# A change to a kernel

A Trainium2 kernel in raw Bass. Each change is traced through the code before it is run; then its result is given, and at the end why.

## The inputs

From the reference program:

~~~python
kernel_name = 'mk_metaformer_d1_conv_nchw128_r2_27ddea'
_drawn_inputs = setup_inputs
def setup_inputs(seed: int=0):
    np.random.seed(seed)
    _w = jnp.asarray
    def _rec_inputs():
        import jax
        import jax.numpy as jnp
        _gk = jax.random.key(seed)
        x = -7.109e-05 + 0.9999 * jax.random.normal(jax.random.fold_in(_gk, 1), (8, 64, 128, 128), jnp.float32)
        return x
    x = _rec_inputs()
    def _L0_conv_setup():
        import jax, jax.numpy as jnp
        import numpy as np
        C = 64
        GROUPS = 8
        EPS = 1e-05
        key = jax.random.key(seed)
        ks = jax.random.split(key, 7)
        x = jax.random.normal(ks[0], (8, C, 128, 128), dtype=jnp.float32)
        gn_w = jax.random.normal(ks[1], (C,), dtype=jnp.float32) * 0.02 + 1.0
        gn_b = jax.random.normal(ks[2], (C,), dtype=jnp.float32) * 0.02
        w1 = jax.random.normal(ks[3], (C, C), dtype=jnp.float32) * (1.0 / np.sqrt(C))
        b1 = jax.random.normal(ks[4], (C,), dtype=jnp.float32) * 0.02
        w2 = jax.random.normal(ks[5], (C, C), dtype=jnp.float32) * (1.0 / np.sqrt(C))
        b2 = jax.random.normal(ks[6], (C,), dtype=jnp.float32) * 0.02
        return {'x': x, 'gn_w': gn_w, 'gn_b': gn_b, 'w1': w1, 'b1': b1, 'w2': w2, 'b2': b2}
    _L0_conv_all = _L0_conv_setup()
    _L0_conv_in = {k: v for k, v in _L0_conv_all.items() if k in ('gn_w', 'gn_b', 'w1', 'b1', 'w2', 'b2')}
    del _L0_conv_all
    def _L0_ffn_setup():
        import jax, jax.numpy as jnp
        import numpy as np
        B, S, D, E, H, O, K = (256, 1024, 64, 32, 256, 64, 8)
        key = jax.random.key(seed)
        k0, k1, k2, k3 = jax.random.split(key, 4)
        x = jax.random.normal(k0, (B, S, D), dtype=jnp.float32)
        gate_w = jax.random.normal(k1, (E, D), dtype=jnp.float32) * (1.0 / np.sqrt(D))
        gate_b = jnp.zeros((E,), dtype=jnp.float32)
        weight1 = jax.random.uniform(k2, (E, D + 1, H), dtype=jnp.float32, minval=-1.0, maxval=1.0) * (1.0 / np.sqrt(D + 1))
        weight2 = jax.random.uniform(k3, (E, H + 1, O), dtype=jnp.float32, minval=-1.0, maxval=1.0) * (1.0 / np.sqrt(H + 1))
        return {'x': x, 'gate_w': gate_w, 'gate_b': gate_b, 'weight1': weight1, 'weight2': weight2}
    _L0_ffn_all = _L0_ffn_setup()
    _L0_ffn_in = {k: v for k, v in _L0_ffn_all.items() if k in ('gate_w', 'gate_b', 'weight1', 'weight2')}
    del _L0_ffn_all
    return {'x': x, 'L0_conv_gn_w': _L0_conv_in['gn_w'], 'L0_conv_gn_b': _L0_conv_in['gn_b'], 'L0_conv_w1': _L0_conv_in['w1'], 'L0_conv_b1': _L0_conv_in['b1'], 'L0_conv_w2': _L0_conv_in['w2'], 'L0_conv_b2': _L0_conv_in['b2'], 'L0_ffn_gate_w': _L0_ffn_in['gate_w'], 'L0_ffn_gate_b': _L0_ffn_in['gate_b'], 'L0_ffn_weight1': _L0_ffn_in['weight1'], 'L0_ffn_weight2': _L0_ffn_in['weight2']}
def setup_inputs(seed=0):
    import zlib
    import numpy as np
    out = dict(_drawn_inputs(seed))
    spreads = {'L0_ffn_gate_b': (0.0, 0.8)}
    factors = {'L0_conv_gn_w': 7.238,
     'L0_conv_gn_b': 8.0,
     'L0_conv_b1': 21.524,
     'L0_conv_b2': 5.331,
     'L0_ffn_gate_w': 8.0,
     'L0_ffn_weight1': 8.0,
     'L0_ffn_weight2': 8.0}
    for name, (base, spread) in spreads.items():
        noise = np.random.default_rng([zlib.crc32(name.encode()), seed]).standard_normal(out[name].shape)
        drawn = base * np.exp(spread * noise) if base else spread * noise
        out[name] = jnp.asarray(drawn.astype(out[name].dtype))
    for name, factor in factors.items():
        out[name] = (out[name] * factor).astype(out[name].dtype)
    return out
~~~

## The kernel

This version passes the check below. Parts that the changes do not touch are left out, as marked.

~~~python
from contextlib import ExitStack
import concourse.bass as bass
from concourse import mybir
F32 = mybir.dt.float32
F32R = mybir.dt.float32r
U32 = mybir.dt.uint32
ALU = mybir.AluOpType
ACT = mybir.ActivationFunctionType
AX = mybir.AxisListType
P = 128
C = 64
HALVES = 2
NB = 8
PIX = 128 * 128
HW = PIX // HALVES
CH = 512
SUB = 256
NCH = HW // CH
GRP = 4
NG = NCH // GRP
NE = 32
K = 8
HID = 256
EPS_C = 1e-6
EPS = 1e-5
GN_GROUP = 8
GATHERS = K * NE // P
SHARED = 5
ORDER = (0, 5, 1, 6, 2, 7, 3, 4)
PIECES = 4
PIECE = HW // 2 // PIECES
CAND = PIECES * K
MRG = 2 * CAND + PIECES
STEPS = NCH + 1
L_AT = {1: (0, 1), 2: (2, 3), 3: (4, 5), 8: (6, 7)}
C_AT = {s: tuple(range(GRP * (s - 4), GRP * (s - 3))) for s in range(4, 8)}
S_AT = {9: (0, 1), 10: (2, 3, 4, 5), 11: (6, 7, 8, 9), 12: (10, 11, 12, 13), 13: (14, 15)}
ADD_AT = {10: (0, 1), 11: (2, 3), 12: (4, 5), 13: (6, 7), 14: (8,), 15: (9,), 16: (10, 11)}
LATE_ADD_AT = {0: 12, 1: 13, 2: 14, 3: 15}
MAX_AT, FIND_AT, EXP_AT = {1: 0, 4: 1, 6: 2, 8: 3}, {2: 0, 5: 1, 7: 2, 10: 3}, {3: 0, 6: 1, 8: 2, 11: 3}
SUMX_AT = {0: (0, 1), 1: (2,), 2: (3,)}
PAIR_AT, NORM_AT = (10, 12, 14), (8, 9, 10)
MEAN_AT, RSTD_AT, GN_AT, MERGE_AT = 3, 8, 13, 11
NL, NSPREAD = 2 * PIECES, 2 * NCH
def spreads(s, p1, tl):
    def of(t):
        return ([("L", k) for k in L_AT.get(t, ())] if tl else []) + \
               ([("C", k) for k in C_AT.get(t, ())] + [("S", k) for k in S_AT.get(t, ())] if p1 else [])
    return of(s), sum(len(of(t)) for t in range(s))
def spread_pairs(it):
    if isinstance(it, int):
        return ((it + 1) * NSPREAD if it < 1 else
                2 * NSPREAD + (NL + NSPREAD) * min(it - 1, 6) + NL * max(it - 7, 0)) // 2
    return NSPREAD + (NL + NSPREAD) // 2 * (it - 1)
def chunk_of(s):
    return GRP * (s % GRP) + s // GRP
def spread_at(it, kind, k, p1, tl):
    every = [job for s in range(STEPS) for job in spreads(s, p1, tl)[0]]
    i = every.index((kind, k))
    return i % 2, spread_pairs(it) + i // 2 + 1
def mk_metaformer_kernel(nc, x, gn_w, gn_b, w1T, b1, w2T, b2, gateT, gate_b, e_w1, e_w2, *outs):
    ctx = ExitStack()
    with ctx:
        def sb(name, shape, dt=F32):
            return ctx.enter_context(nc.sbuf_tensor(name, shape, dt))
        def bank(name):
            return ctx.enter_context(nc.psum_tensor(name, [P, CH], F32))
        def sem(name):
            return ctx.enter_context(nc.semaphore(name))
        xs = [sb(f"xs{i}", [P, HW]) for i in range(2)]
        us = [sb(f"us{i}", [P, HW]) for i in range(2)]
        lg = [sb(f"lg{i}", [P, HW // 2]) for i in range(2)]
# ... lines 73 to 77 left out
        ident = sb("ident", [P, P])
        stat_w = sb("stat_w", [P, 8, 32])
        spread = sb("spread", [P, 16 * 64], F32R)
        second = sb("second", [P, 1])
        gsel = sb("gsel", [P, P])
# ... lines 83 to 100 left out
        lnv, y0, ta, tb = (sb(n, [P, SUB]) for n in ("lnv", "y0", "ta", "tb"))
# ... lines 102 to 133 left out
        def batches(ap):
            return ap.rearrange("p (b g c) -> p b g c", b=NB, g=GATHERS)
# ... lines 136 to 139 left out
        ew1 = us[0][0:C + 1, :].rearrange("d (e n) -> d e n", e=NE)
        ew2 = xs[0][:, 0:NE * 2 * C].rearrange("p (e k o) -> p e k o", e=NE, k=2)
        eb2 = gbd[0:NE, :]
# ... lines 143 to 161 left out
        w_in, x_in = sem("w_in"), [sem(f"x_in{m}") for m in range(NG)]
        const_p, const_v, const_d, const_t = sem("const_p"), sem("const_v"), sem("const_d"), sem("const_t")
        sumx_done, mean_ready, mean_steps = sem("sumx_done"), sem("mean_ready"), sem("mean_steps")
# ... lines 165 to 172 left out
        sqx_done, grp_done = sem("sqx_done"), sem("grp_done")
# ... lines 174 to 184 left out
        ew_in, l1_done, gelu_done, l2_done = (sem(n) for n in ("ew_in", "l1_done", "gelu_done", "l2_done"))
        eo_ready, ob_done, diag_ready = (sem(n) for n in ("eo_ready", "ob_done", "diag_ready"))
        pxr_done, eq_ready, z_done, add_done, row_ready = (
            sem(n) for n in ("pxr_done", "eq_ready", "z_done", "add_done", "row_ready"))
        pex_done, ebias_ready = sem("pex_done"), sem("ebias_ready")
        pool_steps, const_steps = sem("pool_steps"), sem("const_steps")
        x_h = x.rearrange("b c (h m q n) -> b h c m q n", h=HALVES, m=GRP, q=NG)
        out_ts = [o.rearrange("b (h j p t) c -> b j p h (t c)", h=HALVES, j=NCH, p=P) for o in outs]
        out_rows = [o.rearrange("b p c -> (b p) c") for o in outs]
        def tensor_of(b):
            return max(b - SHARED + 1, 0)
        MEAN_STEPS, RSTD_STEPS, GN_STEPS, TAIL_STEPS = 1, 4, 7, 46
        CONST_P, CONST_V = 1, 1
        def chunk(buf, s):
            j = chunk_of(s)
            return buf[:, CH * j:CH * (j + 1)]
        def piece(buf, i):
            return buf[:, PIECE * i:PIECE * (i + 1)]
        def used(eng, it, kind, k, p1, tl):
            bank, count = spread_at(it, kind, k, p1, tl)
            eng.wait_ge(bc_used[bank], count)
        def first(jobs):
            return len(jobs) // 2 if len(jobs) >= 4 else 0
        def wait(eng, s, value):
            if not isinstance(value, int) or value > 0:
                eng.wait_ge(s, value)
        def hold(eng, cell):
            eng.tensor_tensor(cell, second[:, 0:1], second[:, 0:1], ALU.mult)
        class Steps:
            def __init__(self, eng, s, base):
                self.eng, self.sem, self.base, self.n = eng, s, base, 0
            def __call__(self, ins):
                self.n += 1
                ins.then_inc(self.sem, 1)
                self.eng.wait_ge(self.sem, self.base + self.n)
        def newton(link, v, y, a, eps):
            link(nc.vector.scalar_tensor_tensor(out=a, in0=v, scalar=eps, in1=y, op0=ALU.add, op1=ALU.mult))
            link(nc.vector.scalar_tensor_tensor(out=a, in0=a, scalar=-0.5, in1=y, op0=ALU.mult, op1=ALU.mult))
        block = ctx.enter_context(nc.Block())
        @block.sync
        def _(sp):
            def load(b, m, slot):
                for h in range(HALVES):
                    dst = xs[slot][C * h:C * h + C, :].rearrange("c (k q n) -> c k q n", k=GRP, q=NG)[:, :, m, :]
                    src = x_h[b, h, :, :, m, :] if isinstance(b, int) else \
                        x_h[bass.ds(b, 1), h, :, :, m, :].rearrange("a c m n -> (a c) m n")
                    sp.dma_start(dst, src).then_inc(x_in[m], 16)
            for m in range(NG):
                load(0, m, 0)
            for vec, src in enumerate((gn_w, gn_b, b1, b2)):
                for h in range(HALVES):
                    sp.dma_start(vecs[C * h:C * h + C, vec:vec + 1], src.rearrange("(c a) -> c a", a=1)).then_inc(w_in, 16)
            sp.dma_start(gate_bias[:], gate_b.rearrange("(e a) -> e a", a=1)).then_inc(w_in, 16)
            sp.wait_ge(const_d, 1)
            for h in range(HALVES):
                r = slice(C * h, C * h + C)
                sp.dma_start(w1bd[r, r], w1T).then_inc(w_in, 16)
                sp.dma_start(w2bd[r, r], w2T).then_inc(w_in, 16)
                sp.dma_start(gbd[r, NE * h:NE * h + NE], gateT).then_inc(w_in, 16)
            for m in range(NG):
                load(1, m, 1)
            def iteration(it, par, loads):
                for s in range(NCH + 1):
                    if s < NCH:
                        sp.wait_ge(tok_done, it * NCH + s + 1)
                        if isinstance(it, int):
                            q = tensor_of(it)
                            dst = out_ts[q][it if q == 0 else 0, chunk_of(s)]
                        else:
                            dst = out_ts[0][bass.ds(it, 1), chunk_of(s)].rearrange("a p h n -> (a p) h n")
                        sp.dma_start(dst, tok[s % 2][:].rearrange("p h t c -> p h (t c)")).then_inc(stored[s % 2], 16)
                    if loads and (s > GRP and s % GRP == 1 or s == NCH):
                        m = NG - 1 if s == NCH else s // GRP - 1
                        sp.wait_ge(grp_done, it * NG + m + 1)
                        load(it + 2, m, par)
            iteration(0, 0, True)
            with sp.Fori(0, 2) as i:
                iteration(2 * i + 1, 1, True)
                iteration(2 * i + 2, 0, True)
            iteration(5, 1, True)
            iteration(6, 0, False)
            sp.wait_ge(grp_done, 7 * NG)
            sp.dma_start(ew1, e_w1.rearrange("e d n -> d e n")).then_inc(ew_in, 16)
            for k in range(2):
                sp.dma_start(ew2[:, :, k, :], e_w2[:, k * P:(k + 1) * P, :].rearrange("e p o -> p e o")).then_inc(ew_in, 16)
            sp.dma_start(eb2, e_w2[:, HID, :]).then_inc(ew_in, 16)
            iteration(7, 1, False)
        @block.tensor
        def _(pe):
            def sub_sum(dst, src, s, sub, start):
                c, q = s % GRP, 2 * (s // GRP) + sub
                col = CH * chunk_of(s) if src.shape[-1] == HW else CH * (s % GRP)
                return pe.matmul(dst[32 * c:32 * c + 32], stat_w[:, q, :], src[:, col + SUB * sub:col + SUB * sub + SUB],
                                 start=start, stop=True, skip_group_check=True)
            def sum_group(dst, src, m, first):
                for sub in range(2):
                    for c in range(GRP):
                        mm = sub_sum(dst, src, GRP * m + c, sub, first and m == 0 and sub == 0)
                return mm
            def spread_chunk(dst, stat, j):
                c = j // GRP
                for sub in range(2):
                    w = 2 * C * (2 * (j % GRP) + sub)
                    mm = pe.matmul(dst[:, SUB * sub:SUB * sub + SUB], spread[32 * c:32 * c + 32, w:w + 2 * C],
                                   stat[32 * c:32 * c + 32, :], start=True, stop=True)
                return mm
            def iteration(it, par, p1, p2, tl):
                b, n, t = it, it + 1, it - 1
                nxt = 1 - par
                def spread_stat(job, i, s):
                    kind, k = job
                    if kind == "L" and k == 0:
                        pe.wait_ge(rstd2_ready, t + 1)
                    if kind == "C" and k == 0:
                        pe.wait_ge(mean_ready, n + 1)
                    if kind == "S" and k == 0:
                        pe.wait_ge(rstd_ready, n + 1)
                    wait(pe, bc_used[i % 2], spread_pairs(it) + i // 2)
                    if kind == "L":
                        for h in range(2):
                            j = 2 * k + h
                            c, w = j // GRP, 4 * C * (j % GRP)
                            mm = pe.matmul(bc[i % 2][:, SUB * h:SUB * h + SUB], spread[32 * c:32 * c + 32, w:w + 4 * C:2],
                                           rstd2_s[32 * c:32 * c + 32, :], start=True, stop=True)
                    else:
                        mm = spread_chunk(bc[i % 2], mean_s if kind == "C" else rstd_s, chunk_of(k))
                    mm.then_inc(bc_filled[i % 2], 1)
                def conv1(b, par, s):
                    if s == 0:
                        pe.wait_ge(w1n_ready, 2 * (b + 1))
                    wait(pe, h_done, NCH * b + s)
                    pe.matmul(pc[:], w1n[par][:], chunk(us[par], s), start=True, stop=True).then_inc(c_done, 1)
                def conv2(s):
                    pe.wait_ge(h_done, NCH * b + s + 1)
                    wait(pe, x1_done, NCH * b + s)
                    pe.matmul(pd[:], w2bd[:], hid[s % 2][:], start=True, stop=True).then_inc(d_done, 1)
                def logits_and_tokens(s):
                    pe.wait_ge(x1_done, NCH * b + s + 1)
                    wait(pe, lcopy_done, NCH * b + s)
                    col = CH * chunk_of(s)
                    for slot in range(2):
                        mm = pe.matmul(lgp[C * slot:C * slot + C], gcen[:],
                                       xs[par][:, col + SUB * slot:col + SUB * slot + SUB], start=True, stop=True)
                    mm.then_inc(e_done, 1)
                    wait(pe, tok_done, NCH * b + s)
                    for k in range(4):
                        mm = pe.transpose(pt[:, P * k:P * k + P], xs[par][:, col + k:col + CH:4], ident[:])
                    mm.then_inc(t_done, 1)
                for s in range(STEPS):
                    jobs, before = spreads(s, p1, tl)
                    jobs = [(job, before + i, s) for i, job in enumerate(jobs)]
                    if p2 and s + 1 < NCH:
                        conv1(b, par, s + 1)
                    if p1 and s == GN_AT + 2:
                        pe.wait_ge(gnred_ready, 2 * (n + 1))
                        pe.matmul(gn_p, gsel[:], gs[:], start=True, stop=True).then_inc(gnps_done, 1)
                    if tl and s == MERGE_AT + 1:
                        pe.wait_ge(top_ready, PIECES * (t + 1))
                        pe.wait_ge(expl_done, PIECES * (t + 1))
                        if p1:
                            pe.wait_ge(rstd_ready, n + 1)
                        for r in range(4):
                            mm = pe.matmul(mrg_p[:, MRG * r:MRG * r + MRG], ident[:, NE * r:NE * r + NE], cnd[:],
                                           start=True, stop=True)
                        mm.then_inc(mrg_done, 1)
                    for job in jobs[:first(jobs)]:
                        spread_stat(*job)
                    if p2 and s >= 1:
                        logits_and_tokens(s - 1)
                    if p2 and not p1 and s in PAIR_AT:
                        spread_pixels(PAIR_AT.index(s))
                    if not p1 and not p2 and s == 4:
                        pe.wait_ge(ew_in, 64)
                        pe.wait_ge(tok_done, NCH * NB)
                        for par in range(2):
                            mm = pe.matmul(pt[C * par:C * par + C, 0:NE], eb2, ident[0:NE, 0:NE], start=True, stop=True)
                        mm.then_inc(pex_done, 1)
                        pe.wait_ge(z_ready, 1)
                        pe.wait_ge(h_done, NCH * NB)
                        pool_rows(0, 6)
                    if p2 and s < NCH:
                        conv2(s)
# ... lines 367 to 384 left out
                    if p2 and (s > GRP and s % GRP == 1 or s == NCH):
                        m = NG - 1 if s == NCH else s // GRP - 1
                        pe.wait_ge(sqx_done, NCH * b + GRP * (m + 1))
                        sum_group(st2[:, SUB:2 * SUB], sqx[:].rearrange("p g n -> p (g n)"), m, False).then_inc(grp_done, 1)
                    if p1 and s in SUMX_AT:
                        if s == 0:
# ... lines 391 to 396 left out
                        if m == NG - 1:
                            mm.then_inc(sumx_done, 1)
            def pool_rows(b0, b1):
                for b in range(b0, b1):
                    for g in range(GATHERS):
                        mm = pe.matmul(pc[0:C, NE * b:NE * b + NE], zs[:, b, g, :], esel[:],
                                       start=(g == 0), stop=(g == GATHERS - 1))
                mm.then_inc(pool_done, 1)
            def spread_pixels(p):
                pe.wait_ge(diag_ready, p + 1)
                wait(pe, eq_ready, p - 1)
                pe.matmul(bc[p % 2][:], ones[:], diags[p], start=True, stop=True).then_inc(pxr_done, 1)
            pe.wait_ge(const_v, CONST_V)
            pe.wait_ge(w_in, 16 * 15)
            pe.matmul(pe_b[:, 0:C], cen[:], gbd[:], start=True, stop=True).then_inc(const_t, 1)
            pe.wait_ge(const_v, CONST_V + 1)
            iteration(-1, 1, True, False, False)
            iteration(0, 0, True, True, False)
            with pe.Fori(0, 3) as i:
                iteration(2 * i + 1, 1, True, True, True)
                iteration(2 * i + 2, 0, True, True, True)
            iteration(7, 1, False, True, True)
            iteration(8, 0, False, False, True)
            spread_pixels(3)
            pe.wait_ge(z_ready, 2)
            pool_rows(6, NB)
# ... lines 423 to 460 left out
        def _(act):
            def rsqrt_start(v, ln, y, eps, ln_done, y_ready, count):
                nc.scalar.activation(ln, v, ACT.Ln, bias=eps).then_inc(ln_done, 1)
                act.wait_ge(ln_done, count)
                nc.scalar.activation(y, ln, ACT.Exp, scale=-0.5).then_inc(y_ready, 1)
            def token_rsqrt(part, b0, b1):
                act.wait_ge(rvar_ready, part + 1)
                n = slice(GATHERS * b0, GATHERS * b1)
                rsqrt_start(tr[:, 1, n], tr[:, 3, n], tr[:, 2, n], 0.0, rln_done, ry_ready, part + 1)
            def iteration(it, par, p1, p2, tl):
                b, n, t = it, it + 1, it - 1
                nxt = 1 - par
                def relu(b, par, s):
                    act.wait_ge(c_done, NCH * b + s + 1)
                    wait(act, d_done, NCH * b + s - 1)
                    if s == 0:
                        act.wait_ge(w1n_ready, 2 * (b + 1))
                    nc.scalar.activation(hid[s % 2][:], pc[:], ACT.Relu, bias=b1n[:, par:par + 1]).then_inc(h_done, 1)
                def square_xc(k):
                    used(act, it, "C", k, p1, tl)
                    wait(act, sumsq_done, NG * n + k // GRP)
                    nc.scalar.activation(sqc[:, k % GRP, :], chunk(us[nxt], k), ACT.Square).then_inc(sqc_done, 1)
                def square_u(k):
                    used(act, it, "S", k, p1, tl)
                    wait(act, usq_done, NCH * n + k - 1)
                    if k == 0:
                        wait(act, gnred_ready, 2 * n)
                    nc.scalar.activation(junk[:, k % 2, :], chunk(us[nxt], k), ACT.Square,
                                         accum_out=gsq[:, k:k + 1]).then_inc(usq_done, 1)
                for s in range(STEPS):
                    def squares(at, late):
                        ks = C_AT.get(at, S_AT.get(at, ())) if p1 else ()
                        for k in ks[len(ks) // 2:] if late else ks[:len(ks) // 2]:
                            (square_xc if at in C_AT else square_u)(k)
# ... lines 495 to 497 left out
                    if p2 and s >= 1:
                        act.wait_ge(e_done, NCH * b + s)
                        j = chunk_of(s - 1)
                        nc.scalar.activation(lg[par][:, SUB * j:SUB * (j + 1)], lgp, ACT.Copy).then_inc(lcopy_done, 1)
                        act.wait_ge(t_done, NCH * b + s)
                        wait(act, stored[(s - 1) % 2], 16 * (8 * b + (s - 1) // 2))
                        nc.scalar.activation(tok[(s - 1) % 2][:].rearrange("p h t c -> p t h c"),
                                             pt[:].rearrange("p (t h c) -> p t h c", t=4, h=2), ACT.Copy).then_inc(tok_done, 1)
                    squares(s, False)
                    if tl and s == 0:
                        act.wait_ge(grp_done, NG * (t + 1))
                        nc.scalar.activation(ta[:], st2[:, 0:SUB], ACT.Square).then_inc(msq_done, 1)
                        act.wait_ge(var2_ready, t + 1)
                        rsqrt_start(v2[:], ta[:], y2[:], 0.0, ln2_done, y2_ready, t + 1)
                    if p1 and s == RSTD_AT:
                        act.wait_ge(sumsq_done, NG * (n + 1))
                        act.wait_ge(const_v, CONST_V)
                        nc.scalar.activation(lnv[:], st1[:, SUB:2 * SUB], ACT.Ln, bias=gt[:, 10:11]).then_inc(lnv_done, 1)
                        act.wait_ge(lnv_done, n + 1)
                        nc.scalar.activation(y0[:], lnv[:], ACT.Exp, scale=-0.5).then_inc(y0_ready, 1)
                    if tl and s in EXP_AT:
                        i = EXP_AT[s]
                        act.wait_ge(top_ready, PIECES * t + i + 1)
                        nc.scalar.activation(piece(lg[nxt], i), piece(lg[nxt], i), ACT.Exp, bias=nmax[:, i:i + 1],
                                             accum_out=cnd[:, 2 * CAND + i:2 * CAND + i + 1]).then_inc(expl_done, 1)
                    if p2 and not p1 and s == NORM_AT[1]:
                        token_rsqrt(0, 0, 6)
                    if tl and s == MERGE_AT + 2:
                        act.wait_ge(bias_ready, t + 1)
                        nc.scalar.activation(tval[:], fval[:], ACT.Exp, bias=gbm[:, 1:2]).then_inc(tval_done, 1)
                        nc.scalar.activation(dexp[:], cval[:, 0:4 * CAND:K], ACT.Exp, bias=gbm[:, 1:2]).then_inc(tval_done, 1)
                    if p1 and s == GN_AT + 2:
                        act.wait_ge(gnv_ready, n + 1)
                        rsqrt_start(gt[:, 3:4], gt[:, 8:9], gt[:, 4:5], 0.0, gnln_done, gny_ready, n + 1)
                    if p1 and s == NCH:
# ... lines 533 to 543 left out
            for i in range(4):
                act.wait_ge(l1_done, i + 1)
                nc.scalar.activation(hg[:, CH * i:CH * i + CH], h_banks[i][:], ACT.Gelu).then_inc(gelu_done, 1)
        @block.vector
        def _(dve):
            def iteration(it, par, p1, p2, tl):
                b, n, t = it, it + 1, it - 1
                nxt = 1 - par
                tail = Steps(dve, tail_steps, TAIL_STEPS * t if tl else 0)
                def pix(i):
                    return cnd[:, CAND + K * i:CAND + K * (i + 1)]
                def use_spread(job, i):
# ... lines 556 to 565 left out
                    else:
                        ins = nc.vector.tensor_tensor_reduce(chunk(us[nxt], k), chunk(us[nxt], k), stat, 1.0, 0.0,
                                                             ALU.mult, ALU.add, gsum[:, k:k + 1])
                    ins.then_inc(bc_used[i % 2], 1)
                for s in range(STEPS):
                    jobs, before = spreads(s, p1, tl)
                    jobs = [(job, before + i) for i, job in enumerate(jobs)]
                    if p1 and s == MEAN_AT:
                        link = Steps(dve, mean_steps, MEAN_STEPS * n)
                        dve.wait_ge(sumx_done, n + 1)
                        link(nc.vector.tensor_copy(hi[:], st1[:, 0:SUB]))
                        nc.vector.scalar_tensor_tensor(out=mean_s[:], in0=hi[:].bitcast(F32), scalar=second[:], in1=st1[:, 0:SUB],
                                                       op0=ALU.mult, op1=ALU.add).then_inc(mean_ready, 1)
                    if p1 and s == RSTD_AT + 1:
                        link = Steps(dve, rstd_steps, RSTD_STEPS * n)
# ... lines 581 to 584 left out
                        nc.vector.scalar_tensor_tensor(out=rstd_s[:], in0=hi[:].bitcast(F32), scalar=second[:], in1=tb[:],
                                                       op0=ALU.mult, op1=ALU.add).then_inc(rstd_ready, 1)
                    if p1 and s == GN_AT + 2:
                        link = Steps(dve, gn_steps, GN_STEPS * n)
# ... lines 589 to 648 left out
                    def pixels(half):
                        ks = slice(K // 2 * half, K // 2 * (half + 1))
                        onehot = onehots[p1]
                        shape = [NE, K // 2, 4 * CAND]
                        tail(nc.vector.tensor_tensor(onehot, iota[:].unsqueeze(1).broadcast_to(shape),
                                                     fposf[:, ks].unsqueeze(2).broadcast_to(shape), ALU.is_equal))
                        tail(nc.vector.tensor_tensor(onehot, onehot, cpix[:].unsqueeze(1).broadcast_to(shape), ALU.mult))
                        tail(nc.vector.tensor_reduce(pv[:, ks], onehot, AX.X, ALU.add))
# ... lines 657 to 695 left out
                    if tl and s == GN_AT + 2:
                        nc.vector.tensor_scalar(pv[:, K:2 * K], tval[:], gbm[:, 3:4], None, ALU.mult).then_inc(pv_ready, 1)
                    if p1 and s == GN_AT + 3:
                        if tl:
# ... lines 700 to 702 left out
                    if tl and s == STEPS - 1:
# ... lines 704 to 712 left out
                        tail(nc.vector.tensor_copy(tv_all[:, at, :], pvt[:, GATHERS:].unsqueeze(1)))
                        nc.vector.tensor_scalar(offs[:], offs[:], float(PIX), None, ALU.add).then_inc(idx_ready, 1)
                        assert tail.n == TAIL_STEPS, tail.n
            lns = Steps(dve, ln_steps, 0)
            def token_norm(part, b0, b1, stages=(0, 1, 2)):
                n0, n1 = GATHERS * b0, GATHERS * b1
                shape = [P, n1 - n0, C]
# ... lines 720 to 723 left out
                if 0 in stages:
                    dve.wait_ge(rows_in[part], 16 * GATHERS * (b1 - b0))
                    lns(nc.vector.tensor_reduce(mean, r, AX.X, ALU.add))
                    lns(nc.vector.tensor_scalar(mean, mean, 1.0 / C, None, ALU.mult))
                    lns(nc.vector.tensor_tensor(zz, r, mean.unsqueeze(2).broadcast_to(shape), ALU.subtract))
                if 1 in stages:
                    lns(nc.vector.tensor_tensor(q, zz, zz, ALU.mult))
                    lns(nc.vector.tensor_reduce(var, q, AX.X, ALU.add))
                    nc.vector.tensor_scalar(var, var, 1.0 / C, EPS, ALU.mult, ALU.add).then_inc(rvar_ready, 1)
                if 2 in stages:
                    dve.wait_ge(ry_ready, part + 1)
                    newton(lns, var, y, a, 0.0)
                    lns(nc.vector.scalar_tensor_tensor(out=rs, in0=a, scalar=1.5, in1=y, op0=ALU.add, op1=ALU.mult))
                    lns(nc.vector.tensor_tensor(ws, rs, tv_all[:, b0:b1].rearrange("p b g -> p (b g)"), ALU.mult))
                    nc.vector.tensor_tensor(zz, zz, ws.unsqueeze(2).broadcast_to(shape), ALU.mult).then_inc(z_ready, 1)
            def diagonals(p):
                pairs = px_all[:, 2 * p:2 * p + 2, :].rearrange("p b g -> p (b g)")
                shape = [P, 2 * GATHERS, P]
                nc.vector.tensor_tensor(diags[p].rearrange("p (n i) -> p n i", i=P), ident[:].unsqueeze(1).broadcast_to(shape),
                                        pairs.unsqueeze(2).broadcast_to(shape), ALU.mult).then_inc(diag_ready, 1)
            def equal_pixels(p):
                dve.wait_ge(pxr_done, p + 1)
                for i, b in enumerate((2 * p, 2 * p + 1)):
                    for f in range(GATHERS):
                        ins = nc.vector.tensor_scalar(eq[:, b, f, :], bc[p % 2][:, SUB * i:SUB * i + SUB],
                                                      px_all[:, b, f:f + 1], None, ALU.is_equal)
                ins.then_inc(eq_ready, 1)
                dve.wait_ge(eq_ready, p + 1)
            cv = Steps(dve, const_steps, 0)
# ... lines 753 to 756 left out
            for r in range(4):
                nc.vector.memset(rowoff[32 * r:32 * r + 32, :], float(SUB * (r // 2) + HW * (r % 2)))
            nc.vector.memset(offs[:], 0.0)
            nc.vector.memset(gt[:, 10:11], EPS_C)
            cv(nc.vector.memset(stat_w[:], 0.0))
            sw = stat_w[:].rearrange("p q m -> p (q m)")
            for h in range(HALVES):
                for d in range(2):
                    ins = nc.vector.memset(sw[C * h:C * h + C, h + 16 * d:h + 16 * d + 34 * 7 + 1:34], 1.0 / C)
            cv(ins)
            dve.wait_ge(const_p, CONST_P)
            nc.vector.tensor_copy(spread[:], lg[0][:, 0:1024])
            nc.vector.tensor_copy(rep[:].rearrange("e (k f) -> e k f", k=4),
                                  ident[0:NE, 0:NE].unsqueeze(1).broadcast_to([NE, 4, NE]))
            nc.vector.tensor_reduce(kmask[:], ident[:].rearrange("p (k e) -> p k e", k=4), AX.X, ALU.add)
            cv(nc.vector.tensor_reduce(esel[:], ident[:].rearrange("p (k e) -> p e k", k=4), AX.X, ALU.add))
            cv(nc.vector.memset(cen[:], 0.0))
            for h in range(HALVES):
                ins = nc.vector.memset(cen[C * h:C * h + C, C * h:C * h + C], 1.0 / C)
            cv(ins)
            nc.vector.tensor_tensor(cen[:], ident[:], cen[:], ALU.subtract).then_inc(const_v, 1)
            dve.wait_ge(w_in, 16 * 15)
            dve.wait_ge(const_t, 1)
            nc.vector.tensor_copy(gcen[:], pe_b[:, 0:C]).then_inc(const_v, 1)
            dve.wait_ge(const_v, CONST_V + 1)
            iteration(-1, 1, True, False, False)
            iteration(0, 0, True, True, False)
            with dve.Fori(0, 3) as i:
                iteration(2 * i + 1, 1, True, True, True)
                iteration(2 * i + 2, 0, True, True, True)
            iteration(7, 1, False, True, True)
            iteration(8, 0, False, False, True)
            diagonals(3)
            token_norm(1, 6, NB)
            dve.wait_ge(pool_done, 2)
# ... lines 792 to 799 left out
            for par in range(2):
                rows, shape = slice(C * par, C * par + C), [C, 4, NE // 2, NB]
                ins = nc.vector.tensor_tensor(
                    eot[rows].rearrange("o (b k e) -> o k e b", b=NB, k=4)[:, :, par:NE:2, :],
                    eb2t[rows, par:NE:2].unsqueeze(1).unsqueeze(3).broadcast_to(shape),
                    pd[rows, 0:NE // 2 * NB].rearrange("o (e b) -> o e b", b=NB).unsqueeze(1).broadcast_to(shape), ALU.add)
            ins.then_inc(eo_ready, 1)
            def contributions(i):
                b = ORDER[i]
                dve.wait_ge(ob_done, i + 1)
                shape = [P, GATHERS, C]
                nc.vector.tensor_tensor(zc[:, b], pe_b[:, C * b:C * b + C].unsqueeze(1).broadcast_to(shape),
                                        tv_all[:, b].unsqueeze(2).broadcast_to(shape), ALU.mult).then_inc(z_done, 1)
            dve.wait_ge(ob_done, NB)
            for i in range(NB):
                contributions(i)
            for i, b in enumerate(ORDER):
                dve.wait_ge(add_done, i + 1)
                rv = rows_all[:, b].rearrange("p g c -> p (g c)")
                col = GATHERS * C * (i // 2)
                nc.vector.tensor_tensor(rv, rv, add_banks[i % 2][:, col:col + GATHERS * C], ALU.add).then_inc(row_ready, 1)
        @block.gpsimd
        def _(pool):
            cp = Steps(pool, pool_steps, 0)
            nc.gpsimd.memset(ident[:], 0.0)
            nc.gpsimd.memset(gsel[:], 1.0 / (GN_GROUP * PIX))
            nc.gpsimd.memset(lg[0][:, 0:1024], 0.0)
            nc.gpsimd.memset(second[:], -1.0)
            nc.gpsimd.iota(iota[:], pattern=[[1, 4 * CAND]], base=0, channel_multiplier=0, allow_small_or_imprecise_dtypes=True)
            cp(nc.gpsimd.memset(lg[1][:, 0:1], 0.0))
            cp(nc.gpsimd.affine_select(out=ident[:], in_=ident[:], compare_op=ALU.not_equal, fill=1.0, base=0,
                                       pattern=[[-1, P]], channel_multiplier=1))
            for q in range(4):
                for copy in range(2):
                    v = lg[0][32 * q:32 * q + 32, 0:1024].rearrange("p (r y) -> p r y", r=16)
                    cp(nc.gpsimd.affine_select(out=v, in_=v, compare_op=ALU.not_equal, fill=1.0, base=-16 * copy,
                                               pattern=[[-1, 16], [0, C]], channel_multiplier=1))
                v = second[32 * q:32 * q + 32, :]
                cp(nc.gpsimd.affine_select(out=v, in_=v, compare_op=ALU.is_ge, fill=0.0, base=-16,
                                           pattern=[[0, 1]], channel_multiplier=1))
            for h in range(HALVES):
                v = gsel[C * h:C * h + C, :].rearrange("p (a g i) -> p a g i", a=2, g=C // GN_GROUP)
                pat = [[0, 2], [-GN_GROUP, C // GN_GROUP], [0, GN_GROUP]]
                cp(nc.gpsimd.affine_select(out=v, in_=v, compare_op=ALU.is_ge, fill=0.0, base=0, pattern=pat,
                                           channel_multiplier=1))
                pat = [[0, 2], [GN_GROUP, C // GN_GROUP], [0, GN_GROUP]]
                cp(nc.gpsimd.affine_select(out=v, in_=v, compare_op=ALU.is_ge, fill=0.0, base=GN_GROUP - 1, pattern=pat,
                                           channel_multiplier=-1))
            nc.gpsimd.memset(lg[1][:, 0:1], 0.0).then_inc(const_p, 1)
            def gather(b):
                last = max(b, SHARED - 1)
                for q in range(2):
                    pool.wait_ge(stored[q], 16 * (NCH // 2) * (last + 1))
                pool.wait_ge(idx_ready, last + 1)
                pool.wait_ge(late_ready, 1)
                for g in range(GATHERS):
                    nc.gpsimd.indirect_dma_start(
                        rows_all[:, b, g, :], None, out_rows[tensor_of(b)],
                        bass.IndirectOffsetOnAxis(ap=idx_all[:, b, g:g + 1], axis=0)).then_inc(rows_in[b >= 6], 16)
            def iteration(it, par, p1, p2, tl):
                b, n, t = it, it + 1, it - 1
                nxt = 1 - par
                for s in range(STEPS):
                    if p2 and not p1 and 1 <= s <= 6:
                        gather(s - 1)
                    if p2 and s in LATE_ADD_AT:
                        k = LATE_ADD_AT[s]
                        pool.wait_ge(w1n_ready, 2 * (b + 1))
                        nc.gpsimd.tensor_tensor(chunk(xs[par], k), chunk(xs[par], k), chunk(us[par], k),
                                                ALU.add).then_inc(s_done, 1)
                    if p2 and s < NCH:
                        pool.wait_ge(x1_done, NCH * b + s + 1)
                        wait(pool, grp_done, NG * b + s // GRP)
                        xc = chunk(xs[par], s)
                        nc.gpsimd.tensor_tensor(sqx[:, s % GRP, :], xc, xc, ALU.mult).then_inc(sqx_done, 1)
                    if p1:
                        for k in ADD_AT.get(s, ()):
                            used(pool, it, "S", k, p1, tl)
                            nc.gpsimd.tensor_tensor(chunk(xs[nxt], k), chunk(xs[nxt], k), chunk(us[nxt], k),
                                                    ALU.add).then_inc(s_done, 1)
            iteration(-1, 1, True, False, False)
            iteration(0, 0, True, True, False)
            with pool.Fori(0, 3) as i:
                iteration(2 * i + 1, 1, True, True, True)
                iteration(2 * i + 2, 0, True, True, True)
            iteration(7, 1, False, True, True)
            iteration(8, 0, False, False, True)
            gather(6)
            gather(7)
            before = [0] * len(outs)
            for i, b in enumerate(ORDER):
                pool.wait_ge(row_ready, i + 1)
                q = tensor_of(b)
                for g in range(GATHERS):
                    wait(pool, scattered[q], 16 * before[q])
                    nc.gpsimd.indirect_dma_start(
                        out_rows[q], bass.IndirectOffsetOnAxis(ap=idx_all[:, b, g:g + 1], axis=0),
                        rows_all[:, b, g, :], None).then_inc(scattered[q], 16)
                    before[q] += 1
            for q in range(len(outs)):
                pool.wait_ge(scattered[q], 16 * before[q])
def kernel(x, L0_conv_gn_w, L0_conv_gn_b, L0_conv_w1, L0_conv_b1, L0_conv_w2, L0_conv_b2,
           L0_ffn_gate_w, L0_ffn_gate_b, L0_ffn_weight1, L0_ffn_weight2):
# ... lines 903 to 905 left out
    ins = {
        "x": np.ascontiguousarray(x).reshape(NB, C, PIX),
        "gn_w": L0_conv_gn_w, "gn_b": L0_conv_gn_b,
        "w1T": np.asarray(L0_conv_w1).T, "b1": L0_conv_b1,
        "w2T": np.asarray(L0_conv_w2).T, "b2": L0_conv_b2,
        "gateT": np.asarray(L0_ffn_gate_w).T, "gate_b": L0_ffn_gate_b,
# ... lines 912 to 915 left out
    for name, a in ins.items():
        a = np.ascontiguousarray(a)
        arrays[f"in_{name}"] = a
        args.append(nc.dram_tensor(f"in_{name}", a.shape, mybir.dt.from_np(a.dtype), kind="ExternalInput").ap())
    names = []
    for i, count in enumerate([SHARED] + [1] * (NB - SHARED)):
        names.append(f"out_rows{i}")
        args.append(nc.dram_tensor(names[-1], (count, PIX, C), F32, kind="ExternalOutput").ap())
# ... lines 924 to 928 left out
~~~

## The check

Each version is built for the chip and then run in the instruction-level simulator with its race detector on. The run must end, and the outputs must be finite and agree with the reference within bounds. A version can fail by a data race, a semaphore race, a deadlock, NaN or inf, wrong values, a read of memory that it has not written, or a refusal by the build. The simulator fills memory that was never written with NaN and refuses most reads of bytes that still belong to an earlier tile.

## Change 1, to the kernel above

~~~diff
--- before.py
+++ after.py
@@ -194,7 +194,6 @@
         def tensor_of(b):
             return max(b - SHARED + 1, 0)
         MEAN_STEPS, RSTD_STEPS, GN_STEPS, TAIL_STEPS = 1, 4, 7, 46
-        CONST_P, CONST_V = 1, 1
         def chunk(buf, s):
             j = chunk_of(s)
             return buf[:, CH * j:CH * (j + 1)]
@@ -241,10 +240,21 @@
                 sp.dma_start(w1bd[r, r], w1T).then_inc(w_in, 16)
                 sp.dma_start(w2bd[r, r], w2T).then_inc(w_in, 16)
                 sp.dma_start(gbd[r, NE * h:NE * h + NE], gateT).then_inc(w_in, 16)
+            sp.wait_ge(sumx_done, 1)
             for m in range(NG):
                 load(1, m, 1)
+            def load_weights(part):
+                e = slice(NE // 4 * part, NE // 4 * (part + 1))
+                if part == 0:
+                    sp.wait_ge(grp_done, 7 * NG)
+                    sp.dma_start(eb2, e_w2[:, HID, :]).then_inc(ew_in, 16)
+                sp.dma_start(ew1[:, e], e_w1[e].rearrange("e d n -> d e n")).then_inc(ew_in, 16)
+                for k in range(2):
+                    sp.dma_start(ew2[:, e, k, :], e_w2[e, k * P:(k + 1) * P, :].rearrange("e p o -> p e o")).then_inc(ew_in, 16)
             def iteration(it, par, loads):
                 for s in range(NCH + 1):
+                    if isinstance(it, int) and it == NB - 1 and s in (2, 5, 8, 11):
+                        load_weights((s - 2) // 3)
                     if s < NCH:
                         sp.wait_ge(tok_done, it * NCH + s + 1)
                         if isinstance(it, int):
@@ -263,11 +273,6 @@
                 iteration(2 * i + 2, 0, True)
             iteration(5, 1, True)
             iteration(6, 0, False)
-            sp.wait_ge(grp_done, 7 * NG)
-            sp.dma_start(ew1, e_w1.rearrange("e d n -> d e n")).then_inc(ew_in, 16)
-            for k in range(2):
-                sp.dma_start(ew2[:, :, k, :], e_w2[:, k * P:(k + 1) * P, :].rearrange("e p o -> p e o")).then_inc(ew_in, 16)
-            sp.dma_start(eb2, e_w2[:, HID, :]).then_inc(ew_in, 16)
             iteration(7, 1, False)
         @block.tensor
         def _(pe):
@@ -297,6 +302,8 @@
                         pe.wait_ge(rstd2_ready, t + 1)
                     if kind == "C" and k == 0:
                         pe.wait_ge(mean_ready, n + 1)
+                        if not p2:
+                            pe.wait_ge(const_v, 2)
                     if kind == "S" and k == 0:
                         pe.wait_ge(rstd_ready, n + 1)
                     wait(pe, bc_used[i % 2], spread_pairs(it) + i // 2)
@@ -337,6 +344,9 @@
                         conv1(b, par, s + 1)
                     if p1 and s == GN_AT + 2:
                         pe.wait_ge(gnred_ready, 2 * (n + 1))
+                        if not p2:
+                            pe.wait_ge(const_p, 2)
+                            pe.wait_ge(w_in, 16 * 15)
                         pe.matmul(gn_p, gsel[:], gs[:], start=True, stop=True).then_inc(gnps_done, 1)
                     if tl and s == MERGE_AT + 1:
                         pe.wait_ge(top_ready, PIECES * (t + 1))
@@ -354,7 +364,7 @@
                     if p2 and not p1 and s in PAIR_AT:
                         spread_pixels(PAIR_AT.index(s))
                     if not p1 and not p2 and s == 4:
-                        pe.wait_ge(ew_in, 64)
+                        pe.wait_ge(ew_in, 16 * 13)
                         pe.wait_ge(tok_done, NCH * NB)
                         for par in range(2):
                             mm = pe.matmul(pt[C * par:C * par + C, 0:NE], eb2, ident[0:NE, 0:NE], start=True, stop=True)
@@ -406,11 +416,11 @@
                 pe.wait_ge(diag_ready, p + 1)
                 wait(pe, eq_ready, p - 1)
                 pe.matmul(bc[p % 2][:], ones[:], diags[p], start=True, stop=True).then_inc(pxr_done, 1)
-            pe.wait_ge(const_v, CONST_V)
+            pe.wait_ge(const_v, 1)
+            iteration(-1, 1, True, False, False)
             pe.wait_ge(w_in, 16 * 15)
             pe.matmul(pe_b[:, 0:C], cen[:], gbd[:], start=True, stop=True).then_inc(const_t, 1)
-            pe.wait_ge(const_v, CONST_V + 1)
-            iteration(-1, 1, True, False, False)
+            pe.wait_ge(const_v, 3)
             iteration(0, 0, True, True, False)
             with pe.Fori(0, 3) as i:
                 iteration(2 * i + 1, 1, True, True, True)
@@ -511,7 +521,7 @@
                         rsqrt_start(v2[:], ta[:], y2[:], 0.0, ln2_done, y2_ready, t + 1)
                     if p1 and s == RSTD_AT:
                         act.wait_ge(sumsq_done, NG * (n + 1))
-                        act.wait_ge(const_v, CONST_V)
+                        act.wait_ge(const_v, 2)
                         nc.scalar.activation(lnv[:], st1[:, SUB:2 * SUB], ACT.Ln, bias=gt[:, 10:11]).then_inc(lnv_done, 1)
                         act.wait_ge(lnv_done, n + 1)
                         nc.scalar.activation(y0[:], lnv[:], ACT.Exp, scale=-0.5).then_inc(y0_ready, 1)
@@ -763,9 +773,15 @@
             for h in range(HALVES):
                 for d in range(2):
                     ins = nc.vector.memset(sw[C * h:C * h + C, h + 16 * d:h + 16 * d + 34 * 7 + 1:34], 1.0 / C)
-            cv(ins)
-            dve.wait_ge(const_p, CONST_P)
-            nc.vector.tensor_copy(spread[:], lg[0][:, 0:1024])
+            ins.then_inc(const_v, 1)
+            dve.wait_ge(const_p, 1)
+            for q in range(4):
+                r = slice(32 * q, 32 * q + 32)
+                lo, up = (ident[r, 32 * q + 16 * i:32 * q + 16 * (i + 1)] for i in range(2))
+                nc.vector.tensor_tensor(tb[r, 0:16], lo, up, ALU.add)
+                cv(nc.vector.tensor_reduce(tb[r, 16:17], up, AX.X, ALU.add))
+            nc.vector.tensor_copy(spread[:].rearrange("p (r y) -> p r y", y=C), tb[:, 0:16].unsqueeze(2).broadcast_to([P, 16, C]))
+            nc.vector.tensor_scalar(second[:], tb[:, 16:17], -1.0, None, ALU.mult)
             nc.vector.tensor_copy(rep[:].rearrange("e (k f) -> e k f", k=4),
                                   ident[0:NE, 0:NE].unsqueeze(1).broadcast_to([NE, 4, NE]))
             nc.vector.tensor_reduce(kmask[:], ident[:].rearrange("p (k e) -> p k e", k=4), AX.X, ALU.add)
@@ -775,11 +791,10 @@
                 ins = nc.vector.memset(cen[C * h:C * h + C, C * h:C * h + C], 1.0 / C)
             cv(ins)
             nc.vector.tensor_tensor(cen[:], ident[:], cen[:], ALU.subtract).then_inc(const_v, 1)
-            dve.wait_ge(w_in, 16 * 15)
+            dve.wait_ge(const_v, 2)
+            iteration(-1, 1, True, False, False)
             dve.wait_ge(const_t, 1)
             nc.vector.tensor_copy(gcen[:], pe_b[:, 0:C]).then_inc(const_v, 1)
-            dve.wait_ge(const_v, CONST_V + 1)
-            iteration(-1, 1, True, False, False)
             iteration(0, 0, True, True, False)
             with dve.Fori(0, 3) as i:
                 iteration(2 * i + 1, 1, True, True, True)
@@ -821,31 +836,20 @@
         @block.gpsimd
         def _(pool):
             cp = Steps(pool, pool_steps, 0)
-            nc.gpsimd.memset(ident[:], 0.0)
-            nc.gpsimd.memset(gsel[:], 1.0 / (GN_GROUP * PIX))
-            nc.gpsimd.memset(lg[0][:, 0:1024], 0.0)
-            nc.gpsimd.memset(second[:], -1.0)
+            cp(nc.gpsimd.memset(ident[:], 0.0))
+            nc.gpsimd.affine_select(out=ident[:], in_=ident[:], compare_op=ALU.not_equal, fill=1.0, base=0,
+                                    pattern=[[-1, P]], channel_multiplier=1).then_inc(const_p, 1)
             nc.gpsimd.iota(iota[:], pattern=[[1, 4 * CAND]], base=0, channel_multiplier=0, allow_small_or_imprecise_dtypes=True)
-            cp(nc.gpsimd.memset(lg[1][:, 0:1], 0.0))
-            cp(nc.gpsimd.affine_select(out=ident[:], in_=ident[:], compare_op=ALU.not_equal, fill=1.0, base=0,
-                                       pattern=[[-1, P]], channel_multiplier=1))
-            for q in range(4):
-                for copy in range(2):
-                    v = lg[0][32 * q:32 * q + 32, 0:1024].rearrange("p (r y) -> p r y", r=16)
-                    cp(nc.gpsimd.affine_select(out=v, in_=v, compare_op=ALU.not_equal, fill=1.0, base=-16 * copy,
-                                               pattern=[[-1, 16], [0, C]], channel_multiplier=1))
-                v = second[32 * q:32 * q + 32, :]
-                cp(nc.gpsimd.affine_select(out=v, in_=v, compare_op=ALU.is_ge, fill=0.0, base=-16,
-                                           pattern=[[0, 1]], channel_multiplier=1))
+            cp(nc.gpsimd.memset(gsel[:], 1.0 / (GN_GROUP * PIX)))
             for h in range(HALVES):
                 v = gsel[C * h:C * h + C, :].rearrange("p (a g i) -> p a g i", a=2, g=C // GN_GROUP)
                 pat = [[0, 2], [-GN_GROUP, C // GN_GROUP], [0, GN_GROUP]]
                 cp(nc.gpsimd.affine_select(out=v, in_=v, compare_op=ALU.is_ge, fill=0.0, base=0, pattern=pat,
                                            channel_multiplier=1))
                 pat = [[0, 2], [GN_GROUP, C // GN_GROUP], [0, GN_GROUP]]
-                cp(nc.gpsimd.affine_select(out=v, in_=v, compare_op=ALU.is_ge, fill=0.0, base=GN_GROUP - 1, pattern=pat,
-                                           channel_multiplier=-1))
-            nc.gpsimd.memset(lg[1][:, 0:1], 0.0).then_inc(const_p, 1)
+                ins = nc.gpsimd.affine_select(out=v, in_=v, compare_op=ALU.is_ge, fill=0.0, base=GN_GROUP - 1, pattern=pat,
+                                              channel_multiplier=-1)
+            ins.then_inc(const_p, 1)
             def gather(b):
                 last = max(b, SHARED - 1)
                 for q in range(2):
@@ -877,6 +881,7 @@
                             used(pool, it, "S", k, p1, tl)
                             nc.gpsimd.tensor_tensor(chunk(xs[nxt], k), chunk(xs[nxt], k), chunk(us[nxt], k),
                                                     ALU.add).then_inc(s_done, 1)
+            pool.wait_ge(const_p, 2)
             iteration(-1, 1, True, False, False)
             iteration(0, 0, True, True, False)
             with pool.Fori(0, 3) as i:
~~~

### Trace

Step 1. The hunks, in order.
- The constants `CONST_P, CONST_V` go away.
- SP: `sp.wait_ge(sumx_done, 1)` is put before `load(1, m, 1)`. `load_weights(part)` touches `ew1` (us[0]), `ew2` (xs[0]), `eb2` (gbd) and `ew_in`, at s = 2, 5, 8, 11 of iteration 7. The old four-DMA block is removed.
- PE: const_v 2 is awaited at the first C job, and const_p 2 with w_in 240 before the `gn_p` matmul, when not p2. The `ew_in` wait becomes 208. The `pe_b` centring matmul moves behind iteration(-1), followed by a wait for const_v 3.
- ACT: const_v 2 before `lnv`.
- DVE: const_v is incremented after `stat_w`. `spread` and `second` come from `ident` through `tb`. The w_in wait is removed, and the `gcen` copy moves behind iteration(-1).
- Pool: fewer constants; const_p is incremented after `ident` and after `gsel`; Pool waits for const_p 2.

Step 2. Names. `CONST_P` and `CONST_V` were used on PE, ACT and DVE. Each printed use is replaced by a literal (1, 2 or 3). An unseen use cannot be judged.

Step 3. SP start. Can `sumx_done` >= 1 depend on load(1)? The sum of iteration(-1) reads xs[0] with `stat_w`. Its needs are load(0), issued first, and const_v 1, which DVE gives without any SP work except what lines 753 to 756 may hold. The weight DMAs come before the wait, so w_in still reaches 16*(8+1+6) = 240. There is no cycle.

Step 4. const_v. The increments are the last `stat_w` memset (1), `cen` (2) and `gcen` (3), all on VectorE, whose queue the Trainium skill calls strict FIFO (PSUM page). The zero fill of `stat_w` is closed by `cv(nc.vector.memset(stat_w[:], 0.0))`. The four strided memsets follow, and the last one increments. PE's wait for 1 therefore covers all of `stat_w`. Waits for 1, 2 and 3 all meet increments of one ordered producer.

Step 5. const_p. Pool zeroes `ident` and waits through cp, then the select increments const_p to 1. DVE waits for 1 and reads only `ident`. The `gsel` fill is under cp. For h = 0 the first select is awaited and the second runs. For h = 1 the rows are 64 to 127, disjoint, and the first select is awaited before the second. The skill's warning on cores concerns reads of another core's partitions. Here each select reads its own rows, and every same-row chain has a wait. The last select raises const_p to 2. The h = 0 second select lies before a later select whose increment is awaited. That closes.

Step 6. `iota` now comes after const_p 1. Does DVE read it unordered? Its reader is `pixels`, under tl, from iteration 1. PE's `gn_p` matmul in iteration(-1) waits for const_p 2, which comes after `iota` and after a cp wait that follows it. `gnps_done` is then raised, and PE's const_t after it in PE order. DVE executes `dve.wait_ge(const_t, 1)` before iteration(0). The order holds on the printed lines.

Step 7. Values of `spread`. The old value was 1 where p % 32 equals r or r + 16. The new `lo + up` has 1 at column r for p % 32 = r or r + 16. Row 37: q = 1, p % 32 = 5, lo[5] = 1, so column 5. Row 127: 31, up[15] = 1, column 15. The copy to `(r y)` with y = 64 gives 16*64 = 1024 columns, as before. The old `second` was -1 for p % 32 >= 16 and otherwise 0. The new one is minus the sum of `up`: -1 for the upper half and -0.0 for the lower. The signed zero times a finite `hi` adds nothing.

Step 8. Hazards on `tb`. Each q writes tb[r, 0:16] and then the reduce to tb[r, 16:17], which is awaited by cv. The sum before it is earlier in the FIFO. At q = 3 both columns are finished before the broadcast copy. Operands start at 0, 32, 64 and 96, both inputs in one quadrant, with shapes [32, 16] and [32, 1]. `second` and `spread` are followed by cv on `esel`, and DVE then waits for const_v 2 before iteration(-1). `tb` is next written at RSTD_AT + 1, long after those awaited steps.

Step 9. Readers of `spread` on PE. In iteration(-1), L jobs are absent (tl False), and C jobs begin at s = 4 with k = 0, where `pe.wait_ge(const_v, 2)` stands. S jobs follow at s = 9. Iteration 8 has p1 False, so the new branch is not entered there. Iteration(-1) sums at s = 0 to 2 need only `stat_w`. `hold` reads `second`; DVE has it by then, and Pool's printed body has no such call.

Step 10. DVE lost its w_in wait. Are `vecs` or `w1bd` read early? PE waits for w_in 240 before raising `gnps_done`, so anything DVE does after reading `gn_p` is ordered. The affine parameters are needed only after the group statistics. The exact reads lie in left-out lines; this is a residual doubt. `gate_bias` serves the tl part, which comes behind const_t, and PE waits for w_in 240 before that too.

Step 11. The moved `pe_b` matmul. It now follows `gn_p` at s = 15 of iteration(-1) closely. If `gn_p` shared the bank of `pe_b`, a DVE read of it would have to be ordered before this matmul. The allocation is left out. If `lgp` is in `pe_b`, sharing would already conflict at s = 15 of iteration 0: after the `gn_p` matmul, `logits_and_tokens(14)` writes `lgp` with only x1_done and lcopy_done waits. `mrg_p` waits for `rstd_ready`, which points at st1 as the reused bank. Nothing printed puts a live iteration(-1) result in `pe_b`.
Then const_t makes DVE copy to `gcen`, const_v goes to 3, and PE waits for 3 before iteration(0) writes logits or uses `gcen`. PE's const_t needs only its own finished iteration(-1) and DVE's const_v 1 and 2. For `cen`, the C job had already waited for const_v 2. There is no deadlock.

Step 12. ACT waits for const_v 2 in every p1 iteration. The semaphore is not lowered, and DVE raises it before its own iteration(-1), so `lnv` cannot starve. `gt[:, 10:11]` was filled earlier in DVE order.

Step 13. Expert weights. Part 0 has 1 + 1 + 2 = 4 DMAs and parts 1 to 3 have 3 each: 13 in all, 208, equal to the PE wait. At s = 2, `(s-2)//3` = 0; at 11 it is 3. The slices are 0:8 through 24:32, full cover. ew1[:, e] is [65, 8, 256], matching `e d n -> d e n`; ew2[:, e, k, :] is [128, 8, 64], matching. All of them follow `grp_done` >= 28, the same gate as before, so xs[0], us[0] and gbd are free no sooner than before. The `gbd` read by the centring matmul is earlier in PE order than grp_done. One total wait covers all thirteen, so mixed completions do not matter. ACT's Gelu sits behind l1_done, and PE consumes the weights after s = 4 of iteration 8. SP issues part 3 at s = 11 of iteration 7 without needing iteration 8.

Step 14. Removed fills of `lg[0]` and `lg[1][:, 0:1]`: the `lg` columns are written by ACT's logit copies before the top-k reads, and `spread` no longer uses them.

Step 15. Weighing. No fault appears on the printed lines. The riskiest new access is the late `pe_b` matmul beside iteration(-1)'s last PSUM readers; `pe.wait_ge(const_v, 3)` closes its later side, and its earlier side rests on an unprinted allocation. Second is DVE's read of the loaded vectors, ordered through PE's `pe.wait_ge(w_in, 16 * 15)` ahead of `gnps_done`. The forecast is a pass.

Verdict before the run: it passes the check (chance of passing: 82 in 100).

### Result

The version passed the check.

## Why change 1 passed

A near version failed with a semaphore race:

~~~text
SemaphoreRace: SP (I-76) increments semaphore 101:x_in0 from 32 to 48 and is not ordered after PE (I-639)'s wait for it >= 32, which can be met by SP (I-52) (incremented it to 16), SP (I-53) (incremented it to 32) and also by SP (I-53) (incremented it to 32) and this update: on hardware the wait may pass after either.
~~~

From that version to this one:

~~~diff
--- before.py
+++ after.py
@@ -241,4 +241,5 @@
                 sp.dma_start(w2bd[r, r], w2T).then_inc(w_in, 16)
                 sp.dma_start(gbd[r, NE * h:NE * h + NE], gateT).then_inc(w_in, 16)
+            sp.wait_ge(sumx_done, 1)
             for m in range(NG):
                 load(1, m, 1)
@@ -881,4 +882,5 @@
                             nc.gpsimd.tensor_tensor(chunk(xs[nxt], k), chunk(xs[nxt], k), chunk(us[nxt], k),
                                                     ALU.add).then_inc(s_done, 1)
+            pool.wait_ge(const_p, 2)
             iteration(-1, 1, True, False, False)
             iteration(0, 0, True, True, False)
~~~

The place most easily broken is the count in `x_in[m]`. `load(0, m, 0)` raises it by 16 for each of two halves, to 32. `load(1, m, 1)` raises the same semaphore to 48 and 64. The change starts `iteration(-1, ...)` on PE before `pe.wait_ge(w_in, 16 * 15)`, so the second image's increments must be ordered after PE's wait for 32, or after the first image's two increments, which that wait counts.

`sp.wait_ge(sumx_done, 1)` does the first. `sumx_done` is raised only `if m == NG - 1`, on the last sum of the first image. By `SUMX_AT` the groups run 0, 1, 2, 3, and PE executes in order, so its group waits come first. The wait makes no cycle: the sums need the first loads, issued earlier, and const_v 1.

The near version lacks that line. It also lacks `pool.wait_ge(const_p, 2)`, which the message does not concern. Its message names SP's increment of `x_in0` from 32 to 48 as unordered with PE's wait for 32. The rule is that an increment which the wait does not count is accepted if it is ordered after the wait or after the increments that the wait counts. The Trainium skill's DMA page gives the harm: two DMAs in flight on one semaphore can fill each other's count before the earlier data has landed.

In the original kernel PE waited for w_in 240 before that iteration; the printed lines do not settle what ordered the counts there.

The trace in hindsight. The forecast was right. Step 3 decided the wait, but only asked whether it could deadlock; no step asked what `sp.wait_ge(sumx_done, 1)` prevents, so the shared `x_in[m]` count was never traced. Step 15 ranked the late `pe_b` matmul riskiest instead. The recounts hold: w_in 240, thirteen weight DMAs for 208, const_v up to 3. Steps 10 and 11 rested on left-out lines and on guesses about vector reads and bank sharing. The pass settles both doubts for the simulator only.

To carry over. When a prologue wait is moved behind the first compute pass, check whether a second round of DMAs on the same semaphore is ordered after the consumer's wait for the first round's count, or after the first round's increments. A new wait should be tested for what it protects as well as for deadlock.
